# A change to a kernel

A Trainium2 kernel in raw Bass. Each change is traced through the code before it is run; then its result is given, and at the end why.

## The inputs

From the reference program:

~~~python
kernel_name = 'mk_cond_resid_d1_seqx_r2_45fdf4'
_drawn_inputs = setup_inputs
def setup_inputs(seed: int=0):
    np.random.seed(seed)
    _w = jnp.asarray
    def _rec_inputs():
        import jax
        import jax.numpy as jnp
        _rk = jax.random.key(seed)
        x = -0.000125 + 0.9999 * jax.random.normal(jax.random.fold_in(_rk, 1), (32, 512, 512), jnp.float32)
        _lenS = 512 - jax.random.randint(jax.random.fold_in(_rk, 7), (32,), 0, max(1, 512 // 4) + 1, jnp.int32)
        _lenS2 = 512 - jax.random.randint(jax.random.fold_in(_rk, 8), (32,), 0, max(1, 512 // 4) + 1, jnp.int32)
        cond_1024 = -0.00493535 + 1.00056 * jax.random.normal(jax.random.fold_in(_rk, 11), (32, 512), jnp.float32)
        return (x, cond_1024)
    x, cond_1024 = _rec_inputs()
    def _L0_cond_setup():
        import jax, jax.numpy as jnp
        import numpy as np
        import math
        N, T, D, H = (64, 256, 512, 512)
        key = jax.random.key(seed)
        k1, k2, k3, k4 = jax.random.split(key, 4)
        x = jax.random.normal(k1, (N, T, D), dtype=jnp.float32)
        h0 = jax.random.normal(k2, (N, H), dtype=jnp.float32)
        Wx = jax.random.normal(k3, (D, 4 * H), dtype=jnp.float32) / math.sqrt(D)
        Wh = jax.random.normal(k4, (H, 4 * H), dtype=jnp.float32) / math.sqrt(H)
        b = jnp.zeros((4 * H,), dtype=jnp.float32)
        return {'x': x, 'h0': h0, 'Wx': Wx, 'Wh': Wh, 'b': b}
    _L0_cond_all = _L0_cond_setup()
    _L0_cond_in = {k: v for k, v in _L0_cond_all.items() if k in ('Wx', 'Wh', 'b')}
    del _L0_cond_all
    return {'x': x, 'cond_1024': cond_1024, 'L0_cond_Wx': _L0_cond_in['Wx'], 'L0_cond_Wh': _L0_cond_in['Wh'], 'L0_cond_b': _L0_cond_in['b']}
def setup_inputs(seed=0):
    import zlib
    import numpy as np
    out = dict(_drawn_inputs(seed))
    spreads = {'L0_cond_b': (0.0, 0.1)}
    factors = {}
    for name, (base, spread) in spreads.items():
        noise = np.random.default_rng([zlib.crc32(name.encode()), seed]).standard_normal(out[name].shape)
        drawn = base * np.exp(spread * noise) if base else spread * noise
        out[name] = jnp.asarray(drawn.astype(out[name].dtype))
    for name, factor in factors.items():
        out[name] = (out[name] * factor).astype(out[name].dtype)
    return out
~~~

## The kernel

This version passes the check below.

~~~python
from contextlib import ExitStack
import concourse.bass as bass
from concourse import mybir
ALU = mybir.AluOpType
ACT = mybir.ActivationFunctionType
F32 = mybir.dt.float32
F16 = mybir.dt.float16
P = 128
GATES = 4
WSCALE = 64.0
CHUNK = 8
GROUP = 4
SLOTS = 4
BODY = 4
PLAIN = 16
PAIR0, GROUP0 = PLAIN // 2, PLAIN // GROUP
P_A11, P_S1, P_S2, P_A12, P_S3, P_S4, P_A22 = range(7)
W_B11, W_B12, W_B21, W_B22 = P_A11, 7, P_A12, P_S4
EARLY, LATE = slice(0, 3), slice(3, 7)
W_PLACE = {W_B11: (0, 0), W_B12: (0, 1), W_B21: (2, 0), W_B22: (2, 1),
           P_S3: (2, 1), P_S1: (0, 1), P_S2: (0, 0), P_A22: (2, 0)}
FORMED = tuple((n, k) for n in (P_S3, P_S1, P_S2, P_A22) for k in range(2))
FORM_AT = (0, 1, 2, 2, 3, 4, 5, 6)
CAST_AT = (3, 4, 5, 6, 7, 8, 9, 10)
REST_AT = (6, 7, 8, 9, 10, 11, 12, 14)
BIAS_AT = 13
HALVED = (0, 6, 7)
A11, S1, S2, A21, A12, S3, S4, A22 = range(8)
F_EARLY, F_LATE = slice(0, 3), slice(4, 8)
def lstm_residual(nc, x, h0, w_x, w_h, bias, out):
    N, T, D = x.shape
    H = h0.shape[1]
    J = D // P
    assert D == H and J * N == P and w_x.shape[1] == GATES * H
    G = GATES * P
    HALF = G // 2
    B = P // 2
    RING = CHUNK * SLOTS
    CHUNKS = T // CHUNK
    assert T % CHUNK == 0 and CHUNK == 2 * GROUP and CHUNKS > SLOTS and GROUP == 4 and BODY == 4
    X_DMA = 16 * J
    UNSCALE = 1.0 / WSCALE
    x_v = [x[:, :, j * P:(j + 1) * P] for j in range(J)]
    out_v = [out[:, :, j * P:(j + 1) * P] for j in range(J)]
    w_v = [w.rearrange("(p k) c -> k p c", k=J)[k] for w in (w_x, w_h) for k in range(J)]
    with ExitStack() as ctx:
        def sb(name, shape, dt):
            return ctx.enter_context(nc.sbuf_tensor(name, shape, dt))
        def psum(name, shape, dt):
            return ctx.enter_context(nc.psum_tensor(name, shape, dt))
        def sem(name):
            return ctx.enter_context(nc.semaphore(name))
        xw_hi = sb("xw_hi", [P, 8, 2, J, HALF], F16)
        xw_lo = sb("xw_lo", [P, 8, 2, J, HALF], F16)
        hw_hi = sb("hw_hi", [P, J, J, G], F16)
        hw_lo = sb("hw_lo", [P, J, J, G], F16)
        w_raw = sb("w_raw", [P, 2 * J, GATES * H], F32)
        bias_rows = sb("bias_rows", [P, G], F32)
        spread = sb("spread", [P, P], F32)
        bias_scaled = sb("bias_scaled", [P, G], F32)
        bias_diff = sb("bias_diff", [P, HALF], F32)
        zeros = sb("zeros", [P, G], F16)
        x_ring = sb("x_ring", [P, RING * P], F32)
        h0_raw = sb("h0_raw", [P, P], F32)
        x_now = sb("x_now", [P, GROUP * P], F32)
        x_blocks = sb("x_blocks", [P, 2, 2, 8, B], F32)
        xT_hi = sb("xT_hi", [P, 2, 7, B], F16)
        xT_lo = sb("xT_lo", [P, 2, 7, B], F16)
        xp_hi = sb("xp_hi", [P, GROUP, J, N], F16)
        xp_lo = sb("xp_lo", [P, GROUP, J, N], F16)
        h_hi = sb("h_hi", [P, P], F16)
        h_lo = sb("h_lo", [P, P], F16)
        h_full = sb("h_full", [P, GROUP, P], F32)
        hT_hi = sb("hT_hi", [P, P], F16)
        hT_lo = sb("hT_lo", [P, P], F16)
        i_f = sb("i_f", [P, 2 * P], F32)
        g_gate = sb("g_gate", [P, P], F32)
        s1t1 = sb("s1t1", [P, HALF], F32)
        o_gate = sb("o_gate", [P, P], F32)
        c_state = sb("c_state", [P, P], F32)
        i_g = sb("i_g", [P, P], F32)
        f_c = sb("f_c", [P, P], F32)
        tanh_c = sb("tanh_c", [P, P], F32)
        even = [psum(f"even{p}", [P, G], F32) for p in range(2)]
        odd = [psum(f"odd{p}", [P, G], F32) for p in range(2)]
        s1t1_sum = psum("s1t1_sum", [P, G], F32)
        plain_even = psum("plain_even", [P, G], F32)
        plain_odd = psum("plain_odd", [P, G], F32)
        IF, OG = slice(0, HALF), slice(HALF, G)
        w_loaded = [sem(f"w_loaded{n}") for n in range(2 * J)]
        w_half_loaded = {n: sem(f"w_half_loaded{n}") for n in HALVED}
        bias_cleared = sem("bias_cleared")
        spread_zeroed = sem("spread_zeroed")
        spread_ready = sem("spread_ready")
        bias_spread = sem("bias_spread")
        bias_ready = sem("bias_ready")
        bias_loaded = sem("bias_loaded")
        h0_loaded = sem("h0_loaded")
        x_first_loaded = sem("x_first_loaded")
        x_loaded = sem("x_loaded")
        out_stored = sem("out_stored")
        w_diff_ready = sem("w_diff_ready")
        xw_hi_ready = [sem(f"xw_hi_ready{n}") for n in range(8)]
        xw_lo_ready = [sem(f"xw_lo_ready{n}") for n in range(8)]
        hw_hi_ready = sem("hw_hi_ready")
        hw_lo_ready = sem("hw_lo_ready")
        bias_diff_ready = sem("bias_diff_ready")
        zeros_ready = sem("zeros_ready")
        banks_open = sem("banks_open")
        c_zeroed = sem("c_zeroed")
        x_now_ready = sem("x_now_ready")
        x_blocks_ready = sem("x_blocks_ready")
        xp_hi_ready = sem("xp_hi_ready")
        xp_ready = sem("xp_ready")
        plain_seeded = sem("plain_seeded")
        early_hi_ready = sem("early_hi_ready")
        early_ready = sem("early_ready")
        late_hi_ready = sem("late_hi_ready")
        late_ready = sem("late_ready")
        a11_done = sem("a11_done")
        s1_done = sem("s1_done")
        s2_done = sem("s2_done")
        s3_done = sem("s3_done")
        a22_done = sem("a22_done")
        seeded = sem("seeded")
        if_even_ready = sem("if_even_ready")
        s1t1_seeded = sem("s1t1_seeded")
        s1t1_ready = sem("s1t1_ready")
        og_even_ready = sem("og_even_ready")
        og_odd_ready = sem("og_odd_ready")
        gates_ready = sem("gates_ready")
        if_ready = [sem(f"if_ready{two}") for two in range(2)]
        g_ready = [sem(f"g_ready{two}") for two in range(2)]
        i_g_ready = [sem(f"i_g_ready{two}") for two in range(2)]
        c_ready = [sem(f"c_ready{two}") for two in range(2)]
        tanh_c_ready = [sem(f"tanh_c_ready{two}") for two in range(2)]
        h_hi_ready = [sem(f"h_hi_ready{two}") for two in range(2)]
        hT_hi_ready = [sem(f"hT_hi_ready{two}") for two in range(2)]
        o_ready = sem("o_ready")
        h_full_ready = sem("h_full_ready")
        h_lo_ready = sem("h_lo_ready")
        hT_lo_ready = sem("hT_lo_ready")
        out_ready = sem("out_ready")
        block = ctx.enter_context(nc.Block())
        def steps(engine, step, body=CHUNK, begin=0):
            with nc.Fori(begin, T // body - 1, engines=(engine,), hint_back_edge=True) as c:
                for s in range(body):
                    step(c * body + s, s, body, c)
            for s in range(body):
                step(T - body + s, s, body - 1 - s, T // body - 1)
        def blocks_count(group, n):
            if isinstance(group, int) and group < GROUP0:
                return group * 2 + min(n, 2)
            return group * 6 + (n - 4 * GROUP0)
        def half_of(a, two):
            return a.rearrange("p (e k) -> p e k", k=J)[:, :, 2 * two:2 * two + 2]
        def ring_of(group):
            return bass.ds(group % (RING // GROUP) * (GROUP * P), GROUP * P)
        def in_ring(j, slot, first=0, count=CHUNK):
            rows = x_ring[j * N:(j + 1) * N, bass.ds(slot * (CHUNK * P) + first * P, count * P)]
            return rows.rearrange("n (t f) -> n t f", f=P)
        def load_first(engine, j):
            engine.dma_start(in_ring(j, 0, 0, GROUP), x_v[j][:, 0:GROUP, :]).then_inc(x_first_loaded, 16)
        def half_columns(gates):
            return slice(gates * HALF * J, (gates + 1) * HALF * J)
        @block.sync
        def _(sp):
            def load_x(slot, t0):
                for j in range(J):
                    sp.dma_start(in_ring(j, slot), x_v[j][:, bass.ds(t0, CHUNK), :]).then_inc(x_loaded, 16)
            def store(slot, t0, first=0, count=CHUNK):
                for j in range(J):
                    sp.dma_start(out_v[j][:, bass.ds(t0 + first, count), :],
                                 in_ring(j, slot, first, count)).then_inc(out_stored, 16)
            def chunk(c, loads=True):
                slot, t_out, t_in = c % SLOTS, c * CHUNK, (c + SLOTS) * CHUNK
                if not isinstance(c, int):
                    slot, t_out, t_in = sp.snap(slot), sp.snap(t_out), sp.snap(t_in)
                sp.wait_ge(out_ready, c * CHUNK + CHUNK)
                store(slot, t_out)
                if loads:
                    sp.wait_ge(x_loaded, (c + SLOTS) * X_DMA)
                    sp.wait_ge(out_stored, c * X_DMA + X_DMA)
                    load_x(slot, t_in)
            for j in range(J // 2):
                load_first(sp, j)
            for n in range(2 * J):
                if n in HALVED:
                    for gates, done in enumerate((w_half_loaded[n], w_loaded[n])):
                        cols = half_columns(gates)
                        sp.dma_start(w_raw[:, n, cols], w_v[n][:, cols]).then_inc(done, 16)
                else:
                    sp.dma_start(w_raw[:, n, :], w_v[n]).then_inc(w_loaded[n], 16)
            for j in range(J):
                sp.dma_start(in_ring(j, 0, GROUP, GROUP), x_v[j][:, GROUP:CHUNK, :]).then_inc(x_loaded, 16)
            for c in range(1, SLOTS):
                sp.wait_ge(x_loaded, c * X_DMA)
                load_x(c, c * CHUNK)
            with sp.Fori(0, CHUNKS - SLOTS) as c:
                chunk(c)
            for c in range(CHUNKS - SLOTS, CHUNKS - 1):
                chunk(c, loads=False)
            slot = (CHUNKS - 1) % SLOTS
            sp.wait_ge(out_ready, T - GROUP)
            store(slot, T - CHUNK, 0, GROUP)
            sp.wait_ge(out_ready, T - 1)
            store(slot, T - CHUNK, GROUP, GROUP - 1)
            sp.wait_ge(out_ready, T)
            sp.dma_start(out[:, T - 1, :].rearrange("n (j f) -> j n f", j=J),
                         x_ring[:, ((slot + 1) * CHUNK - 1) * P:(slot + 1) * CHUNK * P]).then_inc(out_stored, 16)
            sp.wait_ge(out_stored, (CHUNKS + 1) * X_DMA + 16)
        @block.tensor
        def _(pe):
            def product(bank, n, pair, cols=IF, first=0, last=6):
                for g in range(first, last):
                    part, k = divmod(g, 2)
                    x_part, w_part = ((xT_hi, xw_hi), (xT_hi, xw_lo), (xT_lo, xw_hi))[part]
                    for j in range(J):
                        mm = nc.tensor.matmul(bank[j * N:(j + 1) * N, cols], x_part[:, pair, n, k * N:(k + 1) * N],
                                              w_part[:, n, k, j, :], start=False, stop=False, skip_group_check=True)
                return mm
            def recur_add(bank, hT, w, k):
                for j in range(J):
                    mm = nc.tensor.matmul(bank[j * N:(j + 1) * N, :], hT[:, k * N:(k + 1) * N], w[:, k, j, :],
                                          start=False, stop=False, skip_group_check=True)
                return mm
            def plain_bank(s):
                return plain_odd if s % 2 else plain_even
            def plain_add(bank, part, halves, w, slot, k):
                first, last = ((W_B11, W_B12), (W_B21, W_B22))[k // 2]
                blocks = slice(first, last + 1, last - first) if len(halves) == 2 else (first, last)[halves[0]]
                cols = slice(halves[0] * HALF, (halves[-1] + 1) * HALF)
                for j in range(J):
                    nc.tensor.matmul(bank[j * N:(j + 1) * N, cols], part[:, slot, k, :], w[:, blocks, k % 2, j, :],
                                     start=False, stop=False, skip_group_check=True)
            def plain(t):
                if t == 1:
                    pe.wait_ge(bias_ready, 1)
                else:
                    pe.wait_ge(plain_seeded, t - 1)
                pe.wait_ge(xp_ready, t + 1)
                for part, w in ((xp_hi, xw_hi), (xp_hi, xw_lo), (xp_lo, xw_hi)):
                    for k in range(J):
                        plain_add(plain_bank(t), part, (0, 1), w, t % GROUP, k)
            def plain_recur(t):
                pe.wait_ge(hT_hi_ready[0], t + 1)
                for w in (hw_hi, hw_lo):
                    for k in range(J):
                        recur_add(plain_bank(t), hT_hi, w, k)
                pe.wait_ge(hT_lo_ready, t + 1)
                for k in range(J):
                    mm = recur_add(plain_bank(t), hT_lo, hw_hi, k)
                mm.then_inc(gates_ready, 1)
            def keep_going():
                for _ in range(3):
                    for j in range(J):
                        nc.tensor.matmul(s1t1_sum[j * N:(j + 1) * N, :], zeros[:, 0:N], zeros[:, :],
                                         start=True, stop=True)
            def first_step():
                bank = plain_even
                pe.wait_ge(xp_ready, 1)
                for k in range(J):
                    for half in range(2):
                        n = ((W_B11, W_B12), (W_B21, W_B22))[k // 2][half]
                        pe.wait_ge(xw_hi_ready[n], k % 2 + 1)
                        plain_add(bank, xp_hi, (half,), xw_hi, 0, k)
                        plain_add(bank, xp_lo, (half,), xw_hi, 0, k)
                        pe.wait_ge(xw_lo_ready[n], k % 2 + 1)
                        plain_add(bank, xp_hi, (half,), xw_lo, 0, k)
                    keep_going()
                pe.wait_ge(hT_lo_ready, 1)
                for k in range(J):
                    pe.wait_ge(hw_hi_ready, (k + 1) * GATES)
                    recur_add(bank, hT_hi, hw_hi, k)
                    recur_add(bank, hT_lo, hw_hi, k)
                    if k == J - 1:
                        keep_going()
                    pe.wait_ge(hw_lo_ready, k + 1)
                    mm = recur_add(bank, hT_hi, hw_lo, k)
                    if k < J - 1:
                        keep_going()
                mm.then_inc(gates_ready, 1)
            def recur(t, s):
                now, since = t + 1, t + (1 - PLAIN)
                if not isinstance(t, int):
                    now, since = pe.snap(now), pe.snap(since)
                bank = (odd if s % 2 else even)[s // 2 % 2]
                for two, count in enumerate((now, since)):
                    pe.wait_ge(hT_hi_ready[two], count)
                    for k in range(2 * two, 2 * two + 2):
                        for w in (hw_hi, hw_lo):
                            recur_add(bank, hT_hi, w, k)
                pe.wait_ge(hT_lo_ready, now)
                for k in range(J):
                    mm = recur_add(bank, hT_lo, hw_hi, k)
                mm.then_inc(gates_ready, 1)
            def open_pair(q, p):
                pe.wait_ge(seeded, q + (1 - PAIR0))
                pe.wait_ge(early_ready, q + (1 - PAIR0))
                product(odd[p], P_A11, p).then_inc(a11_done, 1)
            def middle(q, p):
                if isinstance(q, int) and q == PAIR0:
                    pe.wait_ge(xw_lo_ready[P_S1], 2)
                    pe.wait_ge(xw_lo_ready[P_S2], 2)
                pe.wait_ge(s1t1_seeded, q + (1 - PAIR0))
                pe.wait_ge(late_ready, q + (1 - PAIR0))
                product(s1t1_sum, P_S1, p).then_inc(s1_done, 1)
                pe.wait_ge(if_even_ready, q + (1 - PAIR0))
                product(even[p], P_A12, p, last=3)
                product(odd[p], P_S2, p).then_inc(s2_done, 1)
            def close_even(q, p):
                if isinstance(q, int) and q == PAIR0:
                    pe.wait_ge(xw_lo_ready[P_S3], 2)
                pe.wait_ge(og_even_ready, q + (1 - PAIR0))
                product(odd[p], P_S3, p).then_inc(s3_done, 1)
                product(even[p], P_A12, p, first=3)
                product(even[p], P_S4, p, cols=OG)
            def close_odd(q, p):
                pe.wait_ge(og_odd_ready, q + (1 - PAIR0))
                product(odd[p], P_A22, p).then_inc(a22_done, 1)
            def step(t, s, left, c, plain_steps=0):
                q, p = c * (BODY // 2) + s // 2, s // 2 % 2
                if plain_steps <= 0:
                    recur(t, s)
                elif t == 0:
                    first_step()
                else:
                    plain_recur(t)
                if plain_steps > 1:
                    plain(t + 1)
                if s % 2 == 0:
                    if left >= 3 and plain_steps <= 2:
                        middle(q + 1, 1 - p)
                    if plain_steps <= 0:
                        close_odd(q, p)
                else:
                    if left >= 2 and plain_steps <= 1:
                        close_even(q + 1, 1 - p)
                    if left >= 4 and plain_steps <= 3:
                        open_pair(q + 2, p)
            pe.wait_ge(zeros_ready, 1)
            for bank in (plain_even, plain_odd, *even, *odd):
                mm = nc.tensor.matmul(bank[:, :], zeros[:, 0:P], zeros[:, :], start=True, stop=True)
            mm.then_inc(banks_open, 1)
            pe.wait_ge(spread_ready, J)
            pe.wait_ge(bias_loaded, 16)
            for bank in (plain_even, plain_odd):
                for j in range(J):
                    mm = nc.tensor.matmul(bank[j * N:(j + 1) * N, :], spread[:, j * N:(j + 1) * N], bias_rows[:, :],
                                          start=False, stop=False, skip_group_check=True)
            mm.then_inc(bias_spread, 1)
            for t in range(PLAIN):
                step(t, t % BODY, BODY, t // BODY, PLAIN - t)
            pe.wait_ge(xw_lo_ready[P_A22], 2)
            steps(mybir.EngineType.PE, step, BODY, begin=PLAIN // BODY)
        @block.scalar
        def _(act):
            def seed(p):
                nc.scalar.activation(odd[p][:, IF], bias_scaled[:, IF], ACT.Copy).then_inc(seeded, 1)
            def seed_s1t1(q):
                if isinstance(q, int) and q == PAIR0:
                    act.wait_ge(bias_diff_ready, 1)
                else:
                    act.wait_ge(s1t1_ready, q - PAIR0)
                nc.scalar.activation(s1t1_sum[:, IF], bias_diff[:, :], ACT.Copy).then_inc(s1t1_seeded, 1)
            def take_s1t1(q):
                act.wait_ge(s1_done, q + (1 - PAIR0))
                if not isinstance(q, int) or q > PAIR0:
                    act.wait_ge(og_odd_ready, q - PAIR0)
                nc.scalar.activation(s1t1[:, :], s1t1_sum[:, IF], ACT.Copy).then_inc(s1t1_ready, 1)
            def seed_plain(t):
                nc.scalar.activation((plain_odd if t % 2 else plain_even)[:, :], bias_scaled[:, :],
                                     ACT.Copy).then_inc(plain_seeded, 1)
            def copy_even(q, p):
                act.wait_ge(a11_done, q + (1 - PAIR0))
                nc.scalar.activation(even[p][:, IF], odd[p][:, IF], ACT.Copy).then_inc(if_even_ready, 1)
            def copy_x(group):
                nc.scalar.activation(x_now[:, :], x_ring[:, ring_of(group)], ACT.Copy).then_inc(x_now_ready, 1)
            def cast_plain(t):
                act.wait_ge(x_blocks_ready, blocks_count(t // GROUP, 2))
                first = (A11, A21)[t % 2]
                nc.scalar.activation(xp_hi[:, t % GROUP, :, :].rearrange("p (h k) e -> p h (k e)", h=2),
                                     x_blocks[:, t // GROUP % 2, t // 2 % 2, first:first + 5:4, :],
                                     ACT.Copy).then_inc(xp_hi_ready, 1)
            def cast_early(group, pair):
                act.wait_ge(x_blocks_ready, blocks_count(group, 5))
                nc.scalar.activation(xT_hi[:, pair % 2, EARLY, :], x_blocks[:, pair // 2 % 2, pair % 2, F_EARLY, :],
                                     ACT.Copy).then_inc(early_hi_ready, 1)
            def cast_late(group, pair):
                act.wait_ge(x_blocks_ready, blocks_count(group, 6))
                nc.scalar.activation(xT_hi[:, pair % 2, LATE, :], x_blocks[:, pair // 2 % 2, pair % 2, F_LATE, :],
                                     ACT.Copy).then_inc(late_hi_ready, 1)
            def step(t, s, left, c):
                q, r = c * (CHUNK // 2) + s // 2, s // 2
                plain_steps = PLAIN - t if isinstance(t, int) else 0
                now, since = t + 1, t + (1 - PLAIN)
                if not isinstance(t, int):
                    now, since = act.snap(now), act.snap(since)
                act.wait_ge(gates_ready, now)
                if plain_steps > 0:
                    bank = plain_odd if s % 2 else plain_even
                    nc.scalar.activation(i_f[:, :], bank[:, IF], ACT.Sigmoid, scale=UNSCALE).then_inc(if_ready[0], 1)
                    nc.scalar.activation(g_gate[:, :], bank[:, 3 * P:4 * P], ACT.Tanh,
                                         scale=UNSCALE).then_inc(g_ready[0], 1)
                else:
                    bank = (odd if s % 2 else even)[r % 2]
                    for two in range(2):
                        i_f_half, bank_half = [a.rearrange("p (g e k) -> p g e k", g=2, k=J)[:, :, :, 2 * two:2 * two + 2]
                                               for a in (i_f[:, :], bank[:, IF])]
                        nc.scalar.activation(i_f_half, bank_half, ACT.Sigmoid,
                                             scale=UNSCALE).then_inc(if_ready[two], 1)
                        nc.scalar.activation(half_of(g_gate[:, :], two), half_of(bank[:, 3 * P:4 * P], two), ACT.Tanh,
                                             scale=UNSCALE).then_inc(g_ready[two], 1)
                nc.scalar.activation(o_gate[:, :], bank[:, 2 * P:3 * P], ACT.Sigmoid,
                                     scale=UNSCALE).then_inc(o_ready, 1)
                if s % 2 and left >= 4 and plain_steps <= 3:
                    if plain_steps <= 0:
                        act.wait_ge(if_ready[1], since)
                    seed(r % 2)
                if plain_steps > 0:
                    act.wait_ge(c_ready[0], now)
                    nc.scalar.activation(tanh_c[:, :], c_state[:, :], ACT.Tanh).then_inc(tanh_c_ready[0], 1)
                else:
                    for two, count in enumerate((now, since)):
                        act.wait_ge(c_ready[two], count)
                        nc.scalar.activation(half_of(tanh_c[:, :], two), half_of(c_state[:, :], two),
                                             ACT.Tanh).then_inc(tanh_c_ready[two], 1)
                if plain_steps > 2:
                    act.wait_ge(o_ready, t + 1)
                    seed_plain(t + 2)
                if s % 2 == 0 and left >= 3 and plain_steps <= 2:
                    take_s1t1(q + 1)
                if plain_steps > GROUP:
                    cast_plain(t + GROUP)
                if s % 2:
                    if left >= 4 and plain_steps <= 3:
                        copy_even(q + 2, r % 2)
                    if left >= 6 and plain_steps <= 5:
                        cast_early(c * 2 + (s + 5) // GROUP, r + 3)
                    if left >= 4 and plain_steps <= 3:
                        seed_s1t1(q + 2)
                if s % GROUP == 0 and left >= CHUNK:
                    if s == 0:
                        act.wait_ge(x_loaded, (c + 2) * X_DMA)
                    act.wait_ge(x_blocks_ready, blocks_count(c * 2 + s // GROUP + 1, 6))
                    copy_x(c * 2 + s // GROUP + 2)
                if s % 2 == 0 and left >= 5 and plain_steps <= 4:
                    if plain_steps <= 0:
                        act.wait_ge(a22_done, q + (1 - PAIR0))
                    cast_late(c * 2 + (s + 4) // GROUP, r + 2)
                for piece, (n, k) in enumerate(FORMED):
                    if plain_steps > 0 and CAST_AT[piece] == t:
                        act.wait_ge(w_diff_ready, piece + 1)
                        split_x_hi(n, *W_PLACE[n], k)
            def split_hi(src, dst):
                return nc.scalar.activation(dst, src, ACT.Copy, scale=WSCALE)
            def split_x_hi(n, k0, gates, k):
                split_hi(w_raw[:, k0 + k, half_columns(gates)].rearrange("p (g j f) -> p g j f", g=2, j=J),
                         xw_hi[:, n, k, :, :].rearrange("p j (g f) -> p g j f", g=2)).then_inc(xw_hi_ready[n], 1)
            def split_h_hi(k):
                src = w_raw[:, J + k, :].rearrange("p (g j f) -> p g j f", g=GATES, j=J)
                dst = hw_hi[:, k, :, :].rearrange("p j (g f) -> p g j f", g=GATES)
                for g in range(GATES):
                    if J + k in HALVED and g < GATES // 2:
                        act.wait_ge(w_half_loaded[J + k], 16)
                    else:
                        act.wait_ge(w_loaded[J + k], 16)
                    split_hi(src[:, g, :, :], dst[:, g, :, :]).then_inc(hw_hi_ready, 1)
            for j in range(J // 2, J):
                load_first(act, j)
            act.wait_ge(bias_cleared, 1)
            act.dma_start(bias_rows[::N, :].rearrange("j (g f) -> j g f", g=GATES),
                          bias.rearrange("(g j f) -> j g f", g=GATES, j=J)).then_inc(bias_loaded, 16)
            act.dma_start(h0_raw[:, :], h0.rearrange("n (j f) -> j n f", j=J)).then_inc(h0_loaded, 16)
            act.preload_act_table_set("sigmoid_and_others")
            act.wait_ge(x_first_loaded, X_DMA)
            copy_x(0)
            for k in range(J):
                for n in ((W_B11, W_B12), (W_B21, W_B22))[k // 2]:
                    act.wait_ge(w_half_loaded[0] if n == W_B11 and k == 0 else w_loaded[k], 16)
                    split_x_hi(n, *W_PLACE[n], k % 2)
                    if n == W_B11 and k < 2:
                        cast_plain(k)
                if k == 0:
                    act.wait_ge(bias_spread, 1)
                    nc.scalar.activation(bias_scaled[:, :], plain_odd[:, :], ACT.Copy).then_inc(bias_ready, 1)
                if k == 2:
                    cast_plain(2)
                    cast_plain(3)
            for k in range(J):
                split_h_hi(k)
            act.wait_ge(x_loaded, X_DMA)
            act.wait_ge(x_blocks_ready, 2)
            copy_x(1)
            for t in range(PLAIN):
                step(t, t % CHUNK, CHUNK, t // CHUNK)
            steps(mybir.EngineType.Activation, step, begin=PLAIN // CHUNK)
        @block.vector
        def _(dve):
            def transpose_h(ready, part, to, done, count, first=0, tiles=J):
                dve.wait_ge(ready, count)
                k = slice(first, first + tiles)
                nc.vector.transpose(to[:, :].rearrange("p (k e) -> p k e", k=J)[:, k, :],
                                    part[:, :].rearrange("p (e k) -> p k e", k=J)[:, k, :]).then_inc(done, 1)
            def transpose_x(group, g, odd):
                dve.wait_ge(x_now_ready, group + 1)
                src = x_now[:, :].rearrange("p (q s e k) -> p q s k e", q=2, s=2, k=J)
                first = (A11, A21)[odd]
                dst = x_blocks[:, g % 2, :, first:first + 5:4, :]
                nc.vector.transpose(dst, src[:, :, odd, :, :]).then_inc(x_blocks_ready, 1)
            def combine(group, g, to, a, b, op, after):
                blocks = x_blocks[:, g % 2, :, :, :]
                dve.wait_ge(x_blocks_ready, blocks_count(group, after))
                nc.vector.tensor_tensor(blocks[:, :, to, :], blocks[:, :, a, :], blocks[:, :, b, :],
                                        op).then_inc(x_blocks_ready, 1)
            def rest_plain(t):
                dve.wait_ge(xp_hi_ready, t + 1)
                first = (A11, A21)[t % 2]
                lo, hi = [a[:, t % GROUP, :, :].rearrange("p (h k) e -> p h (k e)", h=2) for a in (xp_lo, xp_hi)]
                nc.vector.tensor_tensor(lo, x_blocks[:, t // GROUP % 2, t // 2 % 2, first:first + 5:4, :], hi,
                                        ALU.subtract).then_inc(xp_ready, 1)
            def rest_early(q, pair):
                dve.wait_ge(early_hi_ready, q + (1 - PAIR0))
                nc.vector.tensor_tensor(xT_lo[:, pair % 2, EARLY, :], x_blocks[:, pair // 2 % 2, pair % 2, F_EARLY, :],
                                        xT_hi[:, pair % 2, EARLY, :], ALU.subtract).then_inc(early_ready, 1)
            def rest_late(q, pair):
                dve.wait_ge(late_hi_ready, q + (1 - PAIR0))
                nc.vector.tensor_tensor(xT_lo[:, pair % 2, LATE, :], x_blocks[:, pair // 2 % 2, pair % 2, F_LATE, :],
                                        xT_hi[:, pair % 2, LATE, :], ALU.subtract).then_inc(late_ready, 1)
            def fill_og_even(q, p):
                dve.wait_ge(s2_done, q + (1 - PAIR0))
                dve.wait_ge(s1t1_ready, q + (1 - PAIR0))
                nc.vector.tensor_tensor(even[p][:, OG], odd[p][:, IF], s1t1[:, :], ALU.add).then_inc(og_even_ready, 1)
            def fill_og_odd(q, p):
                dve.wait_ge(s3_done, q + (1 - PAIR0))
                nc.vector.tensor_tensor(odd[p][:, OG], odd[p][:, IF], s1t1[:, :], ALU.add).then_inc(og_odd_ready, 1)
            def add_out(group, first, count):
                ring = x_ring[:, bass.ds(group % (RING // GROUP) * (GROUP * P) + first * P, count * P)]
                nc.vector.tensor_tensor(ring, ring, h_full[:, first:first + count, :].rearrange("p r f -> p (r f)"),
                                        ALU.add).then_inc(out_ready, count)
            def forget(two, count):
                dve.wait_ge(if_ready[two], count)
                nc.vector.tensor_tensor(half_of(f_c[:, :], two), half_of(i_f[:, P:2 * P], two),
                                        half_of(c_state[:, :], two), ALU.mult)
            def remember(two, count):
                dve.wait_ge(g_ready[two], count)
                nc.vector.tensor_tensor(half_of(i_g[:, :], two), half_of(i_f[:, 0:P], two), half_of(g_gate[:, :], two),
                                        ALU.mult).then_inc(i_g_ready[two], 1)
            def take_in(two, count):
                dve.wait_ge(i_g_ready[two], count)
                nc.vector.tensor_tensor(half_of(c_state[:, :], two), half_of(i_g[:, :], two), half_of(f_c[:, :], two),
                                        ALU.add).then_inc(c_ready[two], 1)
            def step(t, s, left, c):
                q, r, group = c * (CHUNK // 2) + s // 2, s // 2, c * 2 + s // GROUP
                now, since = t + 1, t + (1 - PLAIN)
                if not isinstance(t, int):
                    now, since = dve.snap(now), dve.snap(since)
                h_now = h_full[:, s % GROUP, :]
                plain_steps = PLAIN - t if isinstance(t, int) else 0
                if plain_steps > 0:
                    dve.wait_ge(if_ready[0], now)
                    nc.vector.tensor_tensor(f_c[:, :], i_f[:, P:2 * P], c_state[:, :], ALU.mult)
                    dve.wait_ge(g_ready[0], now)
                    nc.vector.tensor_tensor(i_g[:, :], i_f[:, 0:P], g_gate[:, :], ALU.mult).then_inc(i_g_ready[0], 1)
                    dve.wait_ge(i_g_ready[0], now)
                    nc.vector.tensor_tensor(c_state[:, :], i_g[:, :], f_c[:, :], ALU.add).then_inc(c_ready[0], 1)
                else:
                    forget(0, now)
                    remember(0, now)
                    forget(1, since)
                    take_in(0, now)
                    remember(1, since)
                    take_in(1, since)
                if plain_steps > 1:
                    dve.wait_ge(tanh_c_ready[0], now)
                    nc.vector.tensor_tensor(h_hi[:, :], o_gate[:, :], tanh_c[:, :], ALU.mult).then_inc(h_hi_ready[0], 1)
                    transpose_h(h_hi_ready[0], h_hi, hT_hi, hT_hi_ready[0], t + 2)
                else:
                    for two, count in enumerate((now, since)):
                        if two == 0 or plain_steps <= 0:
                            dve.wait_ge(tanh_c_ready[two], count)
                        if left:
                            nc.vector.tensor_tensor(half_of(h_hi[:, :], two), half_of(o_gate[:, :], two),
                                                    half_of(tanh_c[:, :], two), ALU.mult).then_inc(h_hi_ready[two], 1)
                            transpose_h(h_hi_ready[two], h_hi, hT_hi, hT_hi_ready[two], (t + 2, t + (2 - PLAIN))[two],
                                        2 * two, 2)
                nc.vector.tensor_tensor(h_now, o_gate[:, :], tanh_c[:, :], ALU.mult).then_inc(h_full_ready, 1)
                dve.wait_ge(h_full_ready, now)
                if left:
                    nc.vector.tensor_tensor(h_lo[:, :], h_now, h_hi[:, :], ALU.subtract).then_inc(h_lo_ready, 1)
                    transpose_h(h_lo_ready, h_lo, hT_lo, hT_lo_ready, t + 2)
                if s % 2 == 0:
                    if left >= 3 and plain_steps <= 2:
                        fill_og_even(q + 1, (r + 1) % 2)
                    if left >= 5 and plain_steps <= 4:
                        rest_late(q + 2, r + 2)
                else:
                    if left >= 2 and plain_steps <= 1:
                        fill_og_odd(q + 1, (r + 1) % 2)
                    if left >= 6 and plain_steps <= 5:
                        rest_early(q + 3, r + 3)
                if plain_steps == PLAIN:
                    rest_plain(2)
                    rest_plain(3)
                    dve.wait_ge(xp_ready, GROUP)
                if plain_steps > GROUP:
                    rest_plain(t + GROUP)
                if left >= CHUNK:
                    ahead, g = group + 2, s // GROUP
                    whole = not isinstance(ahead, int) or ahead >= GROUP0
                    if s % GROUP == 0:
                        transpose_x(ahead, g, 0)
                    if s % GROUP == 1:
                        transpose_x(ahead, g, 1)
                    if s % GROUP == 1 and whole:
                        combine(ahead, g, S1, A21, A22, ALU.add, 2)
                    if s % GROUP == 2 and whole:
                        combine(ahead, g, S3, A11, A21, ALU.subtract, 2)
                        combine(ahead, g, S2, S1, A11, ALU.subtract, 3)
                    if s % GROUP == 3 and whole:
                        combine(ahead, g, S4, A12, S2, ALU.subtract, 5)
                if left == 1:
                    add_out(group, 0, GROUP - 1)
                elif left == 0:
                    add_out(group, GROUP - 1, 1)
                elif s % GROUP == GROUP - 1:
                    add_out(group, 0, GROUP)
                if plain_steps > 0 and t == BIAS_AT:
                    form_bias()
                for piece, (n, k) in enumerate(FORMED):
                    if plain_steps > 0 and FORM_AT[piece] == t:
                        form(n, k)
                    if plain_steps > 0 and REST_AT[piece] == t:
                        split_x_lo(n, *W_PLACE[n], k)
            def form_bias():
                dve.wait_ge(bias_ready, 1)
                nc.vector.tensor_tensor(bias_diff[:, :], bias_scaled[:, HALF:G], bias_scaled[:, 0:HALF],
                                        ALU.subtract).then_inc(bias_diff_ready, 1)
            def form(n, k):
                k0, gates = W_PLACE[n]
                place = raw(k0 + k, gates)
                a, b, op, was, formed = {P_S3: (place, raw(k, 1), ALU.subtract, W_B22, 0),
                                         P_S1: (place, raw(k, 0), ALU.subtract, W_B12, k + 1),
                                         P_S2: (raw(2 + k, 1), place, ALU.add, W_B11, 2 + k + 1),
                                         P_A22: (place, raw(k, 0), ALU.subtract, W_B21, 4 + k + 1)}[n]
                dve.wait_ge(xw_hi_ready[was], k + 1)
                dve.wait_ge(xw_lo_ready[was], k + 1)
                if formed:
                    dve.wait_ge(w_diff_ready, formed)
                nc.vector.tensor_tensor(place, a, b, op).then_inc(w_diff_ready, 1)
            def split_lo(src, hi, lo):
                return nc.vector.scalar_tensor_tensor(out=lo, in0=src, scalar=WSCALE, in1=hi,
                                                      op0=ALU.mult, op1=ALU.subtract)
            def split_x_lo(n, k0, gates, k):
                dve.wait_ge(xw_hi_ready[n], k + 1)
                src = w_raw[:, k0 + k, :].rearrange("p (g j f) -> p g j f", g=GATES, j=J)
                hi = xw_hi[:, n, k, :, :].rearrange("p j (g f) -> p g j f", g=2)
                lo = xw_lo[:, n, k, :, :].rearrange("p j (g f) -> p g j f", g=2)
                for g in range(2):
                    v = split_lo(src[:, 2 * gates + g, :, :], hi[:, g, :, :], lo[:, g, :, :])
                v.then_inc(xw_lo_ready[n], 1)
            def split_h_lo(k):
                src = w_raw[:, J + k, :].rearrange("p (g j f) -> p g j f", g=GATES, j=J)
                hi = hw_hi[:, k, :, :].rearrange("p j (g f) -> p g j f", g=GATES)
                lo = hw_lo[:, k, :, :].rearrange("p j (g f) -> p g j f", g=GATES)
                for g in range(GATES):
                    dve.wait_ge(hw_hi_ready, k * GATES + g + 1)
                    v = split_lo(src[:, g, :, :], hi[:, g, :, :], lo[:, g, :, :])
                v.then_inc(hw_lo_ready, 1)
            def raw(k, gates):
                return w_raw[:, k, gates * HALF * J:(gates + 1) * HALF * J]
            nc.vector.memset(zeros[:, :], 0.0).then_inc(zeros_ready, 1)
            nc.vector.memset(bias_rows[:, :], 0.0).then_inc(bias_cleared, 1)
            nc.vector.memset(spread[:, :], 0.0).then_inc(spread_zeroed, 1)
            nc.vector.memset(c_state[:, :], 0.0).then_inc(c_zeroed, 1)
            dve.wait_ge(spread_zeroed, 1)
            for j in range(J):
                nc.vector.memset(spread[j * N:j * N + 1, j * N:(j + 1) * N], WSCALE).then_inc(spread_ready, 1)
            transpose_x(0, 0, 0)
            transpose_x(0, 0, 1)
            for k in range(J):
                for n in ((W_B11, W_B12), (W_B21, W_B22))[k // 2]:
                    split_x_lo(n, *W_PLACE[n], k % 2)
                    if n == W_B11 and k < 2:
                        rest_plain(k)
            dve.wait_ge(h0_loaded, 16)
            nc.vector.tensor_copy(h_hi[:, :], h0_raw[:, :]).then_inc(h_hi_ready[0], 1)
            transpose_h(h_hi_ready[0], h_hi, hT_hi, hT_hi_ready[0], 1)
            nc.vector.tensor_tensor(h_lo[:, :], h0_raw[:, :], h_hi[:, :], ALU.subtract).then_inc(h_lo_ready, 1)
            transpose_h(h_lo_ready, h_lo, hT_lo, hT_lo_ready, 1)
            for k in range(J):
                split_h_lo(k)
            transpose_x(1, 1, 0)
            transpose_x(1, 1, 1)
            dve.wait_ge(c_zeroed, 1)
            for t in range(PLAIN):
                step(t, t % CHUNK, CHUNK, t // CHUNK)
            steps(mybir.EngineType.DVE, step, begin=PLAIN // CHUNK)
_INS = ['x', 'cond_1024', 'L0_cond_Wx', 'L0_cond_Wh', 'L0_cond_b']
def kernel(**inputs):
    import numpy as _np
    import concourse.bacc as _bacc
    from concourse import mybir as _mybir
    from concourse.bass_utils import run_bass_kernel_spmd as _run
    nc = _bacc.Bacc("TRN2", target_bir_lowering=False, num_devices=1)
    arrays, args = {}, []
    for name in _INS:
        a = _np.ascontiguousarray(inputs[name])
        arrays[f"in_{name}_dram"] = a
        args.append(nc.dram_tensor(f"in_{name}_dram", a.shape, _mybir.dt.from_np(a.dtype), kind="ExternalInput").ap())
    o = nc.dram_tensor("out_0_dram", inputs['x'].shape, _mybir.dt.float32, kind="ExternalOutput").ap()
    lstm_residual(nc, *args, o)
    r = _run(nc, [arrays], core_ids=[0])
    return r.results[0]["out_0_dram"]
~~~

## The check

Each version is built for the chip and then run in the instruction-level simulator with its race detector on. The run must end, and the outputs must be finite and agree with the reference within bounds. A version can fail by a data race, a semaphore race, a deadlock, NaN or inf, wrong values, a read of memory that it has not written, or a refusal by the build. The simulator fills memory that was never written with NaN and refuses most reads of bytes that still belong to an earlier tile.

## Change 1, to the kernel above

~~~diff
--- before.py
+++ after.py
@@ -20,11 +20,11 @@
 W_PLACE = {W_B11: (0, 0), W_B12: (0, 1), W_B21: (2, 0), W_B22: (2, 1),
            P_S3: (2, 1), P_S1: (0, 1), P_S2: (0, 0), P_A22: (2, 0)}
 FORMED = tuple((n, k) for n in (P_S3, P_S1, P_S2, P_A22) for k in range(2))
-FORM_AT = (0, 1, 2, 2, 3, 4, 5, 6)
+FORM_AT = (0, 1, 2, 3, 4, 5, 6, 6)
 CAST_AT = (3, 4, 5, 6, 7, 8, 9, 10)
-REST_AT = (6, 7, 8, 9, 10, 11, 12, 14)
-BIAS_AT = 13
-HALVED = (0, 6, 7)
+REST_AT = (7, 8, 9, 10, 11, 12, 13, 14)
+BIAS_AT = 7
+HALVED = (0, 7)
 A11, S1, S2, A21, A12, S3, S4, A22 = range(8)
 F_EARLY, F_LATE = slice(0, 3), slice(4, 8)
 def lstm_residual(nc, x, h0, w_x, w_h, bias, out):
@@ -62,6 +62,8 @@
         zeros = sb("zeros", [P, G], F16)
         x_ring = sb("x_ring", [P, RING * P], F32)
         h0_raw = sb("h0_raw", [P, P], F32)
+        h0_last = sb("h0_last", [P, N], F32)
+        h0T_last = sb("h0T_last", [P, N], F32)
         x_now = sb("x_now", [P, GROUP * P], F32)
         x_blocks = sb("x_blocks", [P, 2, 2, 8, B], F32)
         xT_hi = sb("xT_hi", [P, 2, 7, B], F16)
@@ -96,6 +98,8 @@
         bias_ready = sem("bias_ready")
         bias_loaded = sem("bias_loaded")
         h0_loaded = sem("h0_loaded")
+        h0_last_ready = sem("h0_last_ready")
+        h0T_last_ready = sem("h0T_last_ready")
         x_first_loaded = sem("x_first_loaded")
         x_loaded = sem("x_loaded")
         out_stored = sem("out_stored")
@@ -244,12 +248,17 @@
                         plain_add(plain_bank(t), part, (0, 1), w, t % GROUP, k)
             def plain_recur(t):
                 pe.wait_ge(hT_hi_ready[0], t + 1)
-                for w in (hw_hi, hw_lo):
-                    for k in range(J):
-                        recur_add(plain_bank(t), hT_hi, w, k)
+                if t == 1:
+                    pe.wait_ge(hw_hi_ready, J * GATES)
+                for k in range(J):
+                    recur_add(plain_bank(t), hT_hi, hw_hi, k)
                 pe.wait_ge(hT_lo_ready, t + 1)
                 for k in range(J):
-                    mm = recur_add(plain_bank(t), hT_lo, hw_hi, k)
+                    recur_add(plain_bank(t), hT_lo, hw_hi, k)
+                if t == 1:
+                    pe.wait_ge(hw_lo_ready, J)
+                for k in range(J):
+                    mm = recur_add(plain_bank(t), hT_hi, hw_lo, k)
                 mm.then_inc(gates_ready, 1)
             def keep_going():
                 for _ in range(3):
@@ -269,16 +278,21 @@
                         plain_add(bank, xp_hi, (half,), xw_lo, 0, k)
                     keep_going()
                 pe.wait_ge(hT_lo_ready, 1)
-                for k in range(J):
+                for k in range(J - 1):
                     pe.wait_ge(hw_hi_ready, (k + 1) * GATES)
                     recur_add(bank, hT_hi, hw_hi, k)
                     recur_add(bank, hT_lo, hw_hi, k)
-                    if k == J - 1:
-                        keep_going()
                     pe.wait_ge(hw_lo_ready, k + 1)
-                    mm = recur_add(bank, hT_hi, hw_lo, k)
-                    if k < J - 1:
-                        keep_going()
+                    recur_add(bank, hT_hi, hw_lo, k)
+                    keep_going()
+                pe.wait_ge(h0T_last_ready, 1)
+                last = w_raw[:, 2 * J - 1, :].rearrange("p (g j f) -> p j g f", g=GATES, j=J)
+                for half, loaded in enumerate((w_half_loaded[2 * J - 1], w_loaded[2 * J - 1])):
+                    pe.wait_ge(loaded, 16)
+                    for j in range(J):
+                        mm = nc.tensor.matmul(bank[j * N:(j + 1) * N, half * HALF:(half + 1) * HALF], h0T_last[:, :],
+                                              last[:, j, 2 * half:2 * half + 2, :],
+                                              start=False, stop=False, skip_group_check=True)
                 mm.then_inc(gates_ready, 1)
             def recur(t, s):
                 now, since = t + 1, t + (1 - PLAIN)
@@ -430,6 +444,10 @@
                     seed_plain(t + 2)
                 if s % 2 == 0 and left >= 3 and plain_steps <= 2:
                     take_s1t1(q + 1)
+                if plain_steps == PLAIN:
+                    act.wait_ge(x_loaded, X_DMA)
+                    act.wait_ge(x_blocks_ready, 2)
+                    copy_x(1)
                 if plain_steps > GROUP:
                     cast_plain(t + GROUP)
                 if s % 2:
@@ -489,9 +507,6 @@
                     cast_plain(3)
             for k in range(J):
                 split_h_hi(k)
-            act.wait_ge(x_loaded, X_DMA)
-            act.wait_ge(x_blocks_ready, 2)
-            copy_x(1)
             for t in range(PLAIN):
                 step(t, t % CHUNK, CHUNK, t // CHUNK)
             steps(mybir.EngineType.Activation, step, begin=PLAIN // CHUNK)
@@ -602,15 +617,19 @@
                 if plain_steps == PLAIN:
                     rest_plain(2)
                     rest_plain(3)
-                    dve.wait_ge(xp_ready, GROUP)
+                    transpose_x(1, 1, 0)
+                    transpose_x(1, 1, 1)
                 if plain_steps > GROUP:
                     rest_plain(t + GROUP)
                 if left >= CHUNK:
                     ahead, g = group + 2, s // GROUP
                     whole = not isinstance(ahead, int) or ahead >= GROUP0
-                    if s % GROUP == 0:
+                    late = plain_steps > PLAIN - GROUP
+                    if plain_steps == PLAIN - 1:
+                        dve.wait_ge(xp_ready, GROUP)
+                    if s % GROUP == late:
                         transpose_x(ahead, g, 0)
-                    if s % GROUP == 1:
+                    if s % GROUP == 1 + late:
                         transpose_x(ahead, g, 1)
                     if s % GROUP == 1 and whole:
                         combine(ahead, g, S1, A21, A22, ALU.add, 2)
@@ -688,10 +707,12 @@
             transpose_h(h_hi_ready[0], h_hi, hT_hi, hT_hi_ready[0], 1)
             nc.vector.tensor_tensor(h_lo[:, :], h0_raw[:, :], h_hi[:, :], ALU.subtract).then_inc(h_lo_ready, 1)
             transpose_h(h_lo_ready, h_lo, hT_lo, hT_lo_ready, 1)
+            nc.vector.tensor_scalar(out=h0_last[:, :], in0=h0_raw[:, :].rearrange("p (e k) -> p e k", k=J)[:, :, J - 1],
+                                    scalar1=WSCALE, scalar2=None, op0=ALU.mult).then_inc(h0_last_ready, 1)
+            dve.wait_ge(h0_last_ready, 1)
+            nc.vector.transpose(h0T_last[:, :], h0_last[:, :]).then_inc(h0T_last_ready, 1)
             for k in range(J):
                 split_h_lo(k)
-            transpose_x(1, 1, 0)
-            transpose_x(1, 1, 1)
             dve.wait_ge(c_zeroed, 1)
             for t in range(PLAIN):
                 step(t, t % CHUNK, CHUNK, t // CHUNK)
~~~

### Trace

1. Hunks in order.
   - Constants: FORM_AT, REST_AT and BIAS_AT move step numbers; HALVED drops 6.
   - SBUF gains h0_last and h0T_last, [128,32] F32 each; semaphores gain h0_last_ready and h0T_last_ready.
   - plain_recur: product order becomes hi·hi, lo·hi, hi·lo, with waits on hw_hi_ready and hw_lo_ready at t == 1.
   - first_step: recurrence k = 3 becomes fp32 matmuls of h0T_last against w_raw[:, 7].
   - ACT: copy_x(1) moves from the prelude into step 0.
   - DVE: transpose_x(1,1,·) moves into step 0, group 2's transposes move to steps 1 and 2, and the xp_ready wait moves to step 1.
   - DVE prelude: tensor_scalar and transpose produce h0T_last.

2. FORM_AT. Pieces are S3,0; S3,1; S1,0; S1,1; S2,0; S2,1; A22,0; A22,1, now formed at steps 0,1,2,3,4,5,6,6. The waits on w_diff_ready are k+1 for S1, 3+k for S2 and 5+k for A22. S2,0 gives count 5 at step 4 and S2,1 gives 6 at step 5, so both A22 pieces at step 6 find their inputs. The four places in w_raw are distinct, so no formed difference is overwritten before its cast.
   CAST_AT 3..10 waits `w_diff_ready, piece + 1`. Piece 3 is formed at step 3 and cast at 6; piece 7 is formed at 6 and cast at 10. No cast waits on a later DVE step.

3. REST_AT is 7..14, so piece p is split at step 7+p after its cast at 3+p. Does PE need a low part before DVE can reach it? middle(8) runs at PE step 14 and waits for S1 (steps 9, 10) and S2 (11, 12). close_even(8) at step 15 waits for S3 (7, 8). A22 (13, 14) is awaited after the plain loop. DVE step 14 waits in fill_og_even for s2_done from middle(8), which needs only parts finished by step 12. No cycle.
   BIAS_AT 7 waits bias_ready, set in the ACT prelude; seed_s1t1(8) at ACT step 13 waits bias_diff_ready. Closed.

4. HALVED. With 6 out, SP loads w_raw[:, 6] by one DMA on w_loaded[6], and split_h_hi(2) takes the `else` branch for every gate. `w_half_loaded[2 * J - 1]` is key 7, still present.

5. Space. Bytes per partition: xw 65536, hw 32768, w_raw 65536, bias_rows through zeros 6656, x_ring 16384, h0_raw 512, x_now 2048, x_blocks 8192, xT 3584, xp 2048, h_hi/h_lo 512, h_full 2048, hT 512, i_f 1024, g_gate 512, s1t1 1024, and five 512-byte tensors 2560. The sum is 211456. Two tensors of 128 bytes make 211712. The Trainium skill's SBUF page gives 224 − 16 = 208 KiB, 212992. 1280 bytes remain; small builder reservations are unseen but would have to exceed that.

6. h0_last. h0_raw partition is j·32+n, free index f = e·4+k. The view `[:, :, J - 1]` is [128,32] with element step 4, times 64. `dve.wait_ge(h0_last_ready, 1)` orders the same-engine read. The DVE transpose works on 32×32 blocks, so h0T_last[j·32+e, n] = 64·h0[n, 4p+3]. w_raw[:, 7] comes from "(p k) c -> k p c" with k = 3, row 4p+3 of Wh. The rows match, and the factor 64 matches the scale that hw_hi carries. h0_raw was awaited by `h0_loaded, 16`.

7. The new matmuls. Stationary [128,32] F32, moving [128,2,128] F32, output [32,256] F32 at partition j·32 inside one 2 KiB bank. Both operands are F32, as in the spread × bias_rows matmuls. `last[:, j, 2*half:2*half+2, :]` covers gates 2·half and 2·half+1, and half_columns(half) is columns 0..1023 or 1024..2047, the same gates; each half waits for its own DMA. No form writes w_raw index 4 to 7. The bank's has_written bits were set by the opening start=True matmul over all partitions, so start=False adds.
   Does step 0 miss a term? k = 0..2 keep three products each, and k = 3 has the full fp32 product. Complete.

8. Removed waits. hw_hi_ready 16 and hw_lo_ready 4 were awaited in first_step; now only 12 and 3 are. The first reader of k = 3 is plain_recur(1), which waits `hw_hi_ready, J * GATES` before hi·hi and `hw_lo_ready, J` before hi·lo. Both totals are reached in the preludes (4·4 and 4). Later steps follow in PE order.

9. Reordered plain_recur. hT_hi is now read last. Can DVE overwrite it early? The DVE write at step t follows `tanh_c_ready[0]`, after ACT's gates_ready t+1, incremented by the last matmul; the skill's TensorE page states that matmuls complete in program order. hT_lo is read earlier and rewritten later still. keep_going still writes s1t1_sum three times after the k = 0..2 recurrences, so its bits stay set, and all of it precedes gates_ready 1.

10. ACT step 0 with DVE step 0. ACT: tanh, seed_plain(2), wait x_loaded 64 and x_blocks_ready 2, copy_x(1) (x_now_ready 2), cast_plain(4) waiting x_blocks_ready 4, then x_loaded 128, x_blocks_ready 4, copy_x(2). DVE: gates work, rest_plain(2), rest_plain(3) (cast in the ACT prelude), transpose_x(1) twice waiting x_now_ready 2, giving counts 3 and 4, then rest_plain(4) waiting xp_hi_ready 5. The chain copy_x(1) → transposes → cast_plain(4) → rest_plain(4) is acyclic. cast_plain(4) reuses xp slot 0 after gates_ready 1, hence after PE's reads. x_now is overwritten by copy_x(2) only after count 4.

11. Group 2. late is True for t = 0..3 (plain_steps 16..13 exceed 12), so transposes fall on steps 1 and 2, with counts 5 and 6. They overwrite x_blocks[:, 0], group 0's blocks. Are those reads finished? Step 1 issues `dve.wait_ge(xp_ready, GROUP)` before the transpose; DVE's increments are in order, so 4 means rest_plain(0..3), each of which had waited for its ACT cast. rest_plain(4) and (5) read x_blocks[:, 1].
   At t = 4 late is False (12 > 12), so group 3 goes at steps 4 and 5, as earlier. copy_x(3) at ACT step 4 waits count 6, met at DVE step 2; cast_plain(8) also waits 6. combine starts only at ahead ≥ 4, step 8, with late False, and the Fori body has plain_steps 0. Middle trip t = 16: transposes at s%4 = 0 and 1, unchanged.

12. Ring accesses. add_out of group 0 at step 3 follows x_now_ready 1, and group 1 at step 7 follows x_now_ready 2, so no copy reads a summed ring. SP's x_loaded increments stay gated in sequence, so 64 and 128 each name definite loads.

13. Weighing. No fault was met. The riskiest new access is the group 2 transpose over x_blocks[:, 0], closed by the moved xp_ready wait; next is the fp32 read of w_raw[:, 7], closed by the two half-load waits. Remaining doubt is the 1280-byte space margin and the acceptance of the new instruction forms. The forecast is a pass.

Verdict before the run: it passes the check (chance of passing: 88 in 100).

### Result

The version passed the check. It also gave the right result on a Trainium2 chip.

## Why change 1 passed

A near version deadlocked:

~~~text
DeadlockException: Deadlock detected!
simulate(): machine quiescent with 13 timeline(s) still parked — deadlock:
  The program has branches, so an instruction said to be still to come may never run.
  Core 0: PE is stuck at I-461 (EventSemaphore, just before kernel.py:293): h0T_last_ready (Sem118) is 0 and must be >= 1. Nothing found on this core adds to it.
  Core 0: PL is stuck at I-4795 (EventSemaphore): barrier_Pool_Activation_PE_DVE_SP_gather (Sem96) is 0 and must be >= 4. SP I-4792 (Drain, just after kernel.py:213) would add 1, but comes 42 instructions after I-4798, where SP is stuck; 3 more instructions would add to it.
  Core 0: SP
~~~

From that version to this one (the hunks that bear on the fault; one other is left out):

~~~diff
--- before.py
+++ after.py
@@ -445,4 +445,8 @@
                 if s % 2 == 0 and left >= 3 and plain_steps <= 2:
                     take_s1t1(q + 1)
+                if plain_steps == PLAIN:
+                    act.wait_ge(x_loaded, X_DMA)
+                    act.wait_ge(x_blocks_ready, 2)
+                    copy_x(1)
                 if plain_steps > GROUP:
                     cast_plain(t + GROUP)
@@ -454,11 +458,5 @@
                     if left >= 4 and plain_steps <= 3:
                         seed_s1t1(q + 2)
-                if plain_steps == PLAIN:
-                    act.wait_ge(x_loaded, X_DMA)
-                    act.wait_ge(x_blocks_ready, 2)
-                    copy_x(1)
-                    act.wait_ge(x_blocks_ready, 4)
-                    copy_x(2)
-                elif s % GROUP == 0 and left >= CHUNK:
+                if s % GROUP == 0 and left >= CHUNK:
                     if s == 0:
                         act.wait_ge(x_loaded, (c + 2) * X_DMA)
@@ -620,5 +618,6 @@
                     rest_plain(2)
                     rest_plain(3)
-                    dve.wait_ge(xp_ready, GROUP)
+                    transpose_x(1, 1, 0)
+                    transpose_x(1, 1, 1)
                 if plain_steps > GROUP:
                     rest_plain(t + GROUP)
@@ -706,8 +708,10 @@
             nc.vector.tensor_tensor(h_lo[:, :], h0_raw[:, :], h_hi[:, :], ALU.subtract).then_inc(h_lo_ready, 1)
             transpose_h(h_lo_ready, h_lo, hT_lo, hT_lo_ready, 1)
+            nc.vector.tensor_scalar(out=h0_last[:, :], in0=h0_raw[:, :].rearrange("p (e k) -> p e k", k=J)[:, :, J - 1],
+                                    scalar1=WSCALE, scalar2=None, op0=ALU.mult).then_inc(h0_last_ready, 1)
+            dve.wait_ge(h0_last_ready, 1)
+            nc.vector.transpose(h0T_last[:, :], h0_last[:, :]).then_inc(h0T_last_ready, 1)
             for k in range(J):
                 split_h_lo(k)
-            transpose_x(1, 1, 0)
-            transpose_x(1, 1, 1)
             dve.wait_ge(c_zeroed, 1)
             for t in range(PLAIN):
~~~

The added wait `pe.wait_ge(h0T_last_ready, 1)` in `first_step` is the easiest place to break. PE issues in order, and the last matmul behind that wait gives `gates_ready` 1, which ACT needs to begin step 0. The only increment is `nc.vector.transpose(h0T_last[:, :], h0_last[:, :]).then_inc(h0T_last_ready, 1)` in the DVE prelude, ahead of every DVE wait on ACT's step 0. The near version lacks that line, and its message says so: PE stuck, `h0T_last_ready (Sem118) is 0`, "Nothing found on this core adds to it". The rule comes from the message and the code: a wait needs an increment that is reached.

The printed diff also shows a second fault, a cycle, not named in the printed part of the message and not run alone. The near DVE prelude held `transpose_x(1, 1, 0)`, waiting for `x_now_ready` 2. Its `copy_x(1)` stood in ACT step 0, behind `act.wait_ge(c_ready[0], now)`, which only DVE step 0 satisfies. Now those transposes follow DVE's state update in step 0, and `copy_x(1)` precedes `cast_plain(t + GROUP)`, which waits for their count of 4.

The trace in hindsight. The forecast was right. Steps 6 and 10 decided it: the first quotes the `h0_last` chain that feeds `h0T_last`, though not the wait on `h0T_last_ready`, and the second orders `copy_x(1)`, the group 1 transposes, `cast_plain(4)` and `rest_plain(4)`. Step 11 is false in "combine starts only at ahead ≥ 4, step 8": `ahead` reaches 4 at step 8, but the first `combine` runs at step 9, under `s % GROUP == 1`; nothing turns on it. Step 5 recounts to 211712 bytes, 1280 below 212992. Its remark on small builder reservations rested on unprinted behaviour; the passing build settles that doubt and the one on the new instruction forms. The stated chip run gave the right result.

To carry over. When a change adds a cross-engine wait and moves work from a prelude into a loop step, check that each wait's increment exists and is issued before its own engine can block on anything that depends on that wait.
